# A change to a kernel

A Trainium2 kernel in raw Bass. Each change is traced through the code before it is run; then its result is given, and at the end why.

## The inputs

From the reference program:

~~~python
kernel_name = 'mk_cond_seq_d4_seqx_r8_e497c7'
~~~

The reference program's inputs, by name, type and shape:

~~~text
x: float32 [4, 256, 128]
cond_1024: float32 [4, 128]
mask_BxSxSx11_ik0: int32 [4, 256, 256, 11]
L0_cond_W_mod: float32 [128, 768]
L0_cond_b_mod: float32 [768]
L0_cond_W_qkv: float32 [128, 3072]
L0_cond_W_out: float32 [1024, 128]
L0_cond_b_out: float32 [128]
L0_cond_W1: float32 [128, 512]
L0_cond_b1: float32 [512]
L0_cond_W2: float32 [512, 128]
L0_cond_b2: float32 [128]
L1_cond_W_self: float32 [128, 256]
L1_cond_b_self: float32 [128]
L1_cond_w_bias: float32 [11]
L1_cond_b_bias: float32 []
L1_cond_Wq: float32 [2, 128, 128]
L1_cond_bq: float32 [2, 128]
L1_cond_Wk: float32 [2, 128, 128]
L1_cond_bk: float32 [2, 128]
L1_cond_Wout: float32 [2, 16, 8, 128]
L1_cond_bout: float32 [2, 128]
L2_cond_ln_g: float32 [128]
L2_cond_ln_b: float32 [128]
L2_cond_Wg: float32 [128, 128]
L2_cond_bg: float32 [128]
L2_cond_Wb: float32 [128, 128]
L2_cond_bb: float32 [128]
L2_cond_Wqkv: float32 [384, 128]
L2_cond_bqkv: float32 [384]
L2_cond_Wp: float32 [128, 128]
L2_cond_bp: float32 [128]
L2_cond_W1: float32 [512, 128]
L2_cond_b1: float32 [512]
L2_cond_W2: float32 [128, 512]
L2_cond_b2: float32 [128]
L3_cond_Wqkv: float32 [128, 384]
L3_cond_Wproj: float32 [128, 128]
L3_cond_bproj: float32 [128]
L3_cond_W1: float32 [128, 512]
L3_cond_b1: float32 [512]
L3_cond_W2: float32 [512, 128]
L3_cond_b2: float32 [128]
L3_cond_g1: float32 [128]
L3_cond_be1: float32 [128]
L3_cond_g2: float32 [128]
L3_cond_be2: float32 [128]
L3_cond_Wada: float32 [128, 768]
L3_cond_bada: float32 [768]
~~~

## The kernel

This version passes the check below. Parts that the changes do not touch are left out, as marked.

~~~python
import math
from contextlib import ExitStack
import concourse.bass as bass
from concourse import mybir
ALU = mybir.AluOpType
ACT = mybir.ActivationFunctionType
AX_X = mybir.AxisListType.X
F32 = mybir.dt.float32
BF16 = mybir.dt.bfloat16
I32 = mybir.dt.int32
B, T, D = 4, 256, 128
ROOMS = 2
H_ROOMS = 3
NT = T // 128
H = 16
DH0 = 64
DH = D // H
FF = 512
FC = FF // 128
NG, NL = 20, 11
# ... lines 21 to 30 left out
    at, out = 0, {}
# ... lines 32 to 43 left out
GH = 4
GROUPS = H // GH
ST_LAG = GH + 2
# ... lines 47 to 50 left out
STACK_ROWS = 9 * DH
W_PARTS = 4
SHIFT_ROW = 96
# ... lines 54 to 58 left out
PARTS = 3
COPIES = PARTS * DH
HEADS_PER_O = {0: 2, 2: 4, 3: 4}
EXP_SCALE = {0: float(DH0) ** -0.5, 2: 1.0, 3: float(DH) ** -0.5}
L1_UNITS = 2 * NT
L1_START = 8
L1_MASK, L1_MAX, L1_EXP, L1_SUM = 1, 2, 3, 4
# ... lines 66 to 72 stand in the diff
def urgency(phase):
    name, *args = phase
# ... lines 75 to 78 left out
    return {"edges": 6, "late mods": 7, "layer1": 5, "norm": 8, "qkv": 9, "mlp": 9}[name]
LIGHT = sorted([("late mods",)] + [(name, b) for name in ("edges", "layer1") for b in range(B)]
               + [("norm", name, b) for name in ("0a", "0b", "2a", "2b", "3a", "3b") for b in range(B)]
               + [("project", *a) for a in ATTENTIONS] + [("qkv", layer, b) for layer in (2, 3) for b in range(B)]
# ... lines 83 to 87 left out
TICKS = {"late mods": 2, "norm": FM_TICK + 2, "edges": 8, "gv": H // 2 + 2 * NT + 1, "attention": 2 * STEPS, "project": len(PROJECT_CHUNKS[0]) + 1,
# ... lines 89 to 91 left out
U_BASE = {a: H * n for n, a in enumerate(ATTENTIONS)}
G_BASE = {a: GROUPS * n for n, a in enumerate(ATTENTIONS)}
O_BASE = {a: sum(H // HEADS_PER_O[x[0]] for x in ATTENTIONS[:n]) for n, a in enumerate(ATTENTIONS)}
FIRST_LATE = B * H
FIRST_LATE_G = B * GROUPS
def pt_slot(u):
# ... lines 98 to 105 stand in the diff
SCORE_TICKS = 2 * H - 1
EDGE_TICKS = 24
def schedule():
    order, ticks, ended = [], {}, {}
    step = 0
    def tick(phase):
# ... lines 112 to 152 left out
    def next_light():
        latest = next(reversed([p for p in ticks if p in LIGHT and p not in SIDE]), None)
        if latest and latest not in ended:
# ... lines 156 to 262 left out
        for key in ("nz", "sf", "q1", "kv1"):
# ... lines 264 to 266 left out
        for tick in range(L1_TICKS):
# ... lines 268 to 284 left out
W_BANK_OF = {key: int(key[0] in SIDE_KEYS or (key[0] == "ff" and key[2] == 1)) for key in WORK}
IN_BANK = [[key for key in WORK if W_BANK_OF[key] == n] for n in range(2)]
def cond_seq_kernel(nc, x_t, adj, w0, wqk0, w1, w2, w3, wp2, wproj3, vecs, rows, out_t):
    with ExitStack() as ctx:
        def sb(name, shape, dt=F32):
            return ctx.enter_context(nc.sbuf_tensor(name, shape, dt))
        def sem(name):
            return ctx.enter_context(nc.semaphore(name))
# ... lines 293 to 323 left out
        qk0 = big[:, :, :].rearrange("p r (c s t) -> p r c s t", c=H // 2, s=2)
        stacks = big[:, :, :].bitcast(BF16).rearrange("p r (s h t) -> p r s h t", s=2, h=H)
        room = sb("room", [128, ROOMS, NT * H * DH0])
        wqk0s = room[:, 0, :].rearrange("p (h n) -> p h n", h=H)
        v0 = room[:, :, :].rearrange("p r (t n) -> p r t n", t=NT)
        room3 = sb("room3", [128, ROOMS, H * T // 2])
        qk0b = room3[:, :, :].bitcast(BF16).rearrange("p r (c s t) -> p r c s t", c=H // 2, s=2)
        parts = room3[:, :, 0:3 * T].bitcast(BF16).rearrange("p r (n s t) -> p r n s t", s=2, n=PARTS)
        rest = room3[:, :, 3 * T:5 * T].rearrange("p r (s t) -> p r s t", s=2)
        oT = sb("oT", [128, ROOMS, 8, T])
        vpad = sb("vpad", [128, H_ROOMS, NT, H, 32])
# ... lines 335 to 344 left out
        wT = sb("wT", [128, 2, 4 * D])
# ... lines 346 to 354 left out
        aff = room4[:, :].rearrange("p (i h m) -> p i h m", i=L1_UNITS, h=H)
# ... lines 356 to 365 left out
        arec = sb("arec", [128, L1_UNITS, H])
        wgt = sb("wgt", [128, 2, H, 32])
        psum = ctx.enter_context(nc.psum_tensor("psum", [128, 8, 512], F32))
        S_BANK, ST_BANK, O_BANK, W_BANK = 0, 2, 4, 6
        scratch = nc.dram_tensor("scratch", [ROOMS, 2, PARTS, DH, H * T], BF16).ap()
# ... lines 371 to 380 left out
        more_consts = sem("more_consts")
# ... lines 382 to 388 left out
        def col(at, name, i=0, n=1):
            return vec[:, VEC_AT[name][0] + i:VEC_AT[name][0] + i + n]
        with nc.Block() as block:
            @block.sync
            def _(sp):
                mod0 = slice(*W0_AT["mod"])
                sp.dma_start(vec[:], vecs).then_inc(first_in, 16)
                sp.dma_start(w0s[:, mod0], w0[:, mod0]).then_inc(first_in, 16)
                sp.dma_start(xT[:, 0, :], x_t[0]).then_inc(x_loaded[0], 16)
                for s in range(2):
                    sp.dma_start(wqk0s[s * DH0:(s + 1) * DH0], wqk0[:, s]).then_inc(wqk_in, 16)
                for b in range(1, B):
                    sp.dma_start(xT[:, b, :], x_t[b]).then_inc(x_loaded[b], 16)
                sp.dma_start(w0s[:, mod0.stop:], w0[:, mod0.stop:]).then_inc(w0_in, 16)
                sp.dma_start(wbias[:], rows[0:1, D:D + NL + 1].broadcast_to([128, NL + 1])).then_inc(wbias_in, 16)
                sp.dma_start(w1s[:], w1).then_inc(weights_in, 16)
                sp.dma_start(w2s[:], w2).then_inc(weights_in, 16)
                sp.dma_start(w3s[:], w3).then_inc(weights_in, 16)
                sp.dma_start(bv2[:], rows[0:1, 0:D].broadcast_to([128, D])).then_inc(weights_in, 16)
# ... lines 408 to 427 left out
            def _(dve):
# ... lines 429 to 437 left out
                nc.vector.tensor_tensor(silu[:, 0, :], silu[:, 2, :], col(0, "cond", 0, B), ALU.mult).then_inc(silu_ready, 1)
# ... lines 439 to 481 left out
        part2_ready = sem("part2_ready")
        part3_ready = sem("part3_ready")
# ... lines 484 to 490 stand in the diff
        negm_hi = sem("negm_hi")
        m2_ready = sem("m2_ready")
# ... lines 493 to 495 left out
        st_full = sem("st_full")
# ... lines 497 to 517 left out
        arec_ready = sem("arec_ready")
        wgt_ready = sem("wgt_ready")
# ... lines 520 to 522 left out
        def bank(key):
            return psum[:, W_BANK + W_BANK_OF[key], :]
        def wait_full(eng, key):
            eng.wait_ge(work_full[W_BANK_OF[key]], IN_BANK[W_BANK_OF[key]].index(key) + 1)
        read_by = {}
        def wait_free(pe, key):
            keys = IN_BANK[W_BANK_OF[key]]
# ... lines 530 to 548 left out
        with nc.Block() as block:
            @block.sync
            def _(sp):
                for b in range(B):
                    if b >= ROOMS:
                        sp.wait_ge(cond_step, 7 * (b - ROOMS) + 4)
                    for n in range(NT):
                        nodes = slice(n * 128, (n + 1) * 128)
                        sp.dma_start(adj_s[:, b % ROOMS, 0, n, :].rearrange("p (m l) -> p m l", l=NL),
                                     adj[b, nodes, 0:NG, :]).then_inc(adj_loaded[b], 16)
                        sp.dma_start(adj_s[:, b % ROOMS, 1, n, :].rearrange("p (m l) -> p m l", l=NL),
                                     adj[b, 0:NG, nodes, :].rearrange("m p l -> p m l")).then_inc(adj_loaded[b], 16)
                sp.wait_ge(pads_zero, 2)
                for src, dst in ((wp2, wpad[2]), (wproj3, wpad[3])):
                    by_j = src.rearrange("(g j d) n -> j d g n", g=4, j=4)
# ... lines 564 to 591 stand in the diff
                sp.wait_ge(out_stored, 16 * B)
            @block.gpsimd
            def _(pool):
                zeros = [0]
                latest = {}
                def attention(layer, b):
                    for i in range(STEPS):
                        yield
                        if 0 <= i - ST_LAG < H and layer == 0:
# ... lines 601 to 604 left out
                            nc.gpsimd.tensor_tensor(pairsum[:, u % SUM_RING, :], pt[:, pt_slot(u), 0:T],
                                                    pt[:, pt_slot(u), T:2 * T], ALU.add
                                                    ).then_inc(pairsum_ready, 1)
                            latest[pairsum_ready] = u + 1
                        g = mT_step(layer, i)
                        if g is not None and layer != 0:
                            at = G_BASE[layer, b] + g
# ... lines 612 to 618 stand in the diff
                        half = {ST_LAG + H // 2: 0, ST_LAG + H: 1}.get(i)
                        if layer == 0 and b >= B - ROOMS and half is not None:
                            for signal, value in latest.items():
                                pool.wait_ge(signal, value)
                            pool.wait_ge(st_full, U_BASE[layer, b] + (half + 1) * H // 2)
                            for n in range(2):
                                at = (2 * half + n) * H * T // 4
                                nc.gpsimd.memset(big[64:128, b % ROOMS, at:at + H * T // 4], 0.0
                                                 ).then_inc(stack_zero, 1)
                            zeros[0] += 2
                            pool.wait_ge(stack_zero, zeros[0])
# ... lines 630 to 636 stand in the diff
                                pool.wait_ge(stack_sel, latest[stack_sel])
                        yield
                def layer1(b):
                    first = L1_UNITS * b
                    for _ in range(L1_START):
                        yield
                    for tick in range(L1_TICKS):
                        i = tick - L1_MASK
                        if 0 <= i < L1_UNITS:
                            pool.wait_ge(aff_masked, first + i + 1)
# ... lines 647 to 649 left out
                            bias = bias1[:, b, d, t * NG:(t + 1) * NG].unsqueeze(1).broadcast_to([128, H, NG])
                            nc.gpsimd.tensor_tensor(aff[:, i], aff[:, i], bias, ALU.add).then_inc(aff_biased, 1)
                            latest[aff_biased] = first + i + 1
                        w = tick - L1_MAX
                        if 0 <= w < L1_UNITS:
                            pool.wait_ge(amax_ready, first + w + 1)
                            pool.wait_ge(aff_biased, first + w + 1)
                            nc.gpsimd.tensor_tensor(aff[:, w], aff[:, w],
# ... lines 658 to 672 stand in the diff
                        yield
                    gb = {"0a": GB0A, "0b": GB0B, "2a": GB2, "2b": SH2, "3a": GB3A, "3b": GB3B}[name]
                    updates = x_before(("norm", name, b))
# ... lines 676 to 679 left out
                    nc.gpsimd.tensor_scalar(xb[:, b], xT[:, b], mod(gb, b), None, ALU.add).then_inc(xb_ready, 1)
                    latest[xb_ready] = NORMS.index(("norm", name, b)) + 1
                def qkv(layer, b):
                    a = QKVS.index(("qkv", layer, b))
                    for _ in range(4):
                        yield
                    pool.wait_ge(rest_ready, 2 * (a + 1))
# ... lines 687 to 693 stand in the diff
                def step(ins):
                    done[0] += 1
                    ins.then_inc(more_step, 1)
                    pool.wait_ge(more_step, done[0])
                step(nc.gpsimd.memset(sel[:], 0.0))
                for at in (0, GH, DH0, DH0 + GH, SHIFT_ROW, SHIFT_ROW + GH):
                    step(nc.gpsimd.affine_select(out=sel[:], in_=sel[:], compare_op=ALU.not_equal, fill=1.0, base=-at,
                                                 pattern=[[-1, GH], [0, 128]], channel_multiplier=1))
# ... lines 702 to 721 left out
                nc.gpsimd.memset(wgt[:], 0.0).then_inc(more_consts, 1)
# ... lines 723 to 726 left out
            def _(act):
# ... lines 728 to 747 left out
                def gv(b):
# ... lines 749 to 752 left out
                    for n in range(H // 2):
                        yield
                        act.wait_ge(g_ready, H // 2 * b + n + 1)
                        nc.scalar.copy(qk0b[:, b % ROOMS, n], qk0[:, b % ROOMS, n]).then_inc(gb_ready, 1)
                    for t in range(NT):
                        if b >= ROOMS:
                            act.wait_ge(pt_used, U_BASE[0, b - ROOMS] + H)
                        act.wait_ge(v_full, 2 * (NT * b + t) + 1)
                        nc.scalar.copy(v0[:, b % ROOMS, t, 0:512], s_bank("V by act", t, b)).then_inc(v_by_act, 1)
                        yield
                        yield
                def attention(layer, b):
                    width = NT * T if layer != 3 else T + 128
                    for i in range(STEPS):
                        yield
                        g = mT_step(layer, i)
                        if g is not None:
# ... lines 770 to 772 left out
                            if layer == 0:
                                nc.scalar.copy(mT[:, at % 2, :], rows).then_inc(mT_ready, 1)
                            else:
                                if at - 2 >= FIRST_LATE_G:
                                    act.wait_ge(mT_spread, at - 2 - FIRST_LATE_G + 1)
                                nc.scalar.copy(mT[SHIFT_ROW:128, at % 2, :], rows[SHIFT_ROW:128]).then_inc(mT_ready, 1)
                        if 0 <= i - ST_LAG < H:
                            u = U_BASE[layer, b] + i - ST_LAG
                            act.wait_ge(st_full, u + 1)
# ... lines 782 to 788 left out
                        if o is not None:
                            o += O_BASE[layer, b]
                            if layer == 0:
                                act.wait_ge(pt_used, U_BASE[layer, b] + i - O_LAG + 1)
# ... lines 793 to 815 left out
                def layer1(b):
                    first = L1_UNITS * b
# ... lines 818 to 833 left out
                    for tick in range(L1_TICKS):
                        w = tick - L1_EXP
                        if 0 <= w < L1_UNITS:
                            act.wait_ge(aff_shifted, first + w + 1)
                            nc.scalar.activation(aff[:, w], aff[:, w], ACT.Exp).then_inc(aff_exp, 1)
                        if tick in L1_COPY:
# ... lines 840 to 844 left out
                            nc.scalar.copy(wT[:, w % 2, :], bank(key)).then_inc(wT_ready, 1)
                            read_by[key] = (wT_ready, first + w + 1)
                        yield
                def qkv(layer, b):
                    a = QKVS.index(("qkv", layer, b))
                    yield
                    if a < ROOMS:
                        act.wait_ge(s_full, U_BASE[ATTENTIONS[B + a - ROOMS]] + H)
                    else:
                        for p in range(PARTS):
                            act.wait_ge(part_in_dram[p], 16 * 2 * (a - ROOMS + 1))
# ... lines 856 to 868 stand in the diff
            def _(dve):
                xb_at = [0] * B
                def gated(key, b, gate, x_updates):
                    wait_full(dve, key)
                    dve.wait_ge(xb_ready, xb_at[b])
                    nc.vector.scalar_tensor_tensor(out=xT[:, b], in0=bank(key)[:, 0:T], scalar=mod(gate, b),
                                                   in1=xb[:, b], op0=ALU.mult, op1=ALU.add
# ... lines 876 to 909 left out
                def gv(b):
# ... lines 911 to 914 left out
                    for n in range(H // 2):
                        if b >= ROOMS and n == 0:
                            dve.wait_ge(st_full, U_BASE[0, b - ROOMS] + H)
# ... lines 918 to 921 left out
                    for t in range(NT):
                        yield
                        if b >= ROOMS:
                            dve.wait_ge(pt_used, U_BASE[0, b - ROOMS] + H)
                        dve.wait_ge(v_full, 2 * (NT * b + t) + 2)
                        nc.vector.tensor_copy(v0[:, b % ROOMS, t, 512:1024], s_bank("V by dve", t, b)).then_inc(v_by_dve, 1)
                        yield
                def attention(layer, b):
                    for i in range(STEPS):
                        for h in score_heads(layer, i):
# ... lines 932 to 943 left out
                            if j == GH - 1:
                                dve.wait_ge(max_done, u + 1)
                                if at >= 2:
                                    dve.wait_ge(mT_full, at - 1)
# ... lines 948 to 954 stand in the diff
                                if layer == 0:
                                    halves = m2[:, g].rearrange("p q (r c) -> p q r c", r=2)
                                    hi, lo = halves[:, :, :, 0:GH], halves[:, :, :, GH:2 * GH]
                                    neg = negm[:, g, 0:NT].unsqueeze(2).broadcast_to([128, NT, 2, GH])
                                else:
                                    hi = m2[:, g, :, SHIFT_ROW:SHIFT_ROW + GH]
                                    lo = m2[:, g, :, SHIFT_ROW + GH:SHIFT_ROW + 2 * GH]
# ... lines 962 to 964 left out
                                nc.vector.tensor_tensor(lo, neg, hi, ALU.subtract).then_inc(m2_ready, 1)
                        o = o_at(layer, i)
                        if o is not None and layer != 0:
                            o += O_BASE[layer, b]
                            dve.wait_ge(pt_used, U_BASE[layer, b] + i - O_LAG + 1)
                            nc.vector.stream_shuffle(rden[:, o % 2, :], psum[:, O_BANK + o % 2, 0:T], [DH] * 32
                                                     ).then_inc(sums_ready, 1)
                        yield
                        o = o_at(layer, i - 1)
                        if o is not None:
# ... lines 975 to 981 stand in the diff
                    for _ in PROJECT_CHUNKS[layer]:
                        yield
# ... lines 984 to 1018 left out
                def edges(b):
# ... lines 1020 to 1025 left out
                    for d in range(2):
                        yield
                        nc.vector.tensor_tensor(adj_w[:, d], adj_m[d], wb, ALU.mult).then_inc(adjw_ready, 1)
                    for d in range(2):
                        yield
                        nc.vector.tensor_reduce(cond1[:, d], adj_m[d], AX_X, ALU.add).then_inc(cond_step, 1)
                    for d in range(2):
                        yield
                        dve.wait_ge(adjw_ready, 2 * b + d + 1)
                        nc.vector.tensor_reduce(vb1[:, d], adj_w[:, d], AX_X, ALU.add).then_inc(cond_step, 1)
# ... lines 1036 to 1046 left out
                def layer1(b):
                    first = L1_UNITS * b
# ... lines 1049 to 1079 left out
                    for tick in range(L1_TICKS):
                        if tick in L1_ADD:
# ... lines 1082 to 1086 left out
                            nc.vector.tensor_tensor(sfb[:, t * 128:(t + 1) * 128], bank(key)[:, 0:128],
                                                    sfb[:, t * 128:(t + 1) * 128], ALU.add).then_inc(y1_sum, 1)
                            read_by[key] = (y1_sum, NT * b + t + 1)
                        i = tick - L1_MASK
                        if 0 <= i < L1_UNITS:
# ... lines 1092 to 1094 left out
                            nc.vector.tensor_tensor(aff[:, i], bank(("s1", i, b))[:, 0:H * NG].rearrange(
                                "p (h m) -> p h m", h=H), keep, ALU.mult).then_inc(aff_masked, 1)
                            read_by["s1", i, b] = (aff_masked, first + i + 1)
                        w = tick - L1_MAX
                        if 0 <= w < L1_UNITS:
                            dve.wait_ge(aff_biased, first + w + 1)
                            nc.vector.tensor_reduce(amax[:, w, :], aff[:, w], AX_X, ALU.max).then_inc(amax_ready, 1)
                        w = tick - L1_SUM
                        if 0 <= w < L1_UNITS:
                            dve.wait_ge(aff_exp, first + w + 1)
# ... lines 1105 to 1110 stand in the diff
                                                           op0=ALU.max, op1=ALU.add).then_inc(x_ready, 1)
                        yield
                def qkv(layer, b):
                    a = QKVS.index(("qkv", layer, b))
                    qk, v = ("qk", layer, b), ("v", layer, b)
                    yield
                    yield
                    dve.wait_ge(part1_ready, 2 * (a + 1))
# ... lines 1119 to 1127 stand in the diff
                    yield
                    wait_full(dve, v)
                    vroom = a % H_ROOMS
                    if a >= H_ROOMS:
                        dve.wait_ge(pt_used, U_BASE[ATTENTIONS[B + a - H_ROOMS]] + H)
                    for t in range(NT):
                        src = bank(v)[:, t * D:(t + 1) * D].rearrange("p (h d) -> p h d", h=H)
                        if layer == 2:
                            ins = nc.vector.tensor_tensor(vpad[:, vroom, t, :, 0:DH], src,
# ... lines 1137 to 1144 left out
            def _(pe):
# ... lines 1146 to 1196 left out
                def attention(layer, b):
                    hpo = HEADS_PER_O[layer]
                    if layer != 0:
                        a = QKVS.index(("qkv", layer, b))
                        vroom = a % H_ROOMS
                    g_base, u_base, o_base = G_BASE[layer, b], U_BASE[layer, b], O_BASE[layer, b]
                    def scores(h):
# ... lines 1204 to 1210 stand in the diff
                                ins = nc.tensor.matmul(bk[:, q * T:(q + 1) * T], lhs, keys, start=True, stop=True)
                            else:
                                at = q * 128
                                nc.tensor.matmul(bk[:, at:at + (q + 1) * 128], lhs, keys[:, 0:(q + 1) * 128],
# ... lines 1215 to 1218 left out
                    def score_pair(pair):
                        pe.wait_ge(gb_ready, H // 2 * b + pair[0] // 2 + 1)
                        for h in pair:
                            wait_s_bank_free(pe, "s", u_base + h)
                        for q in range(NT):
# ... lines 1224 to 1231 stand in the diff
                        wait_s_bank_free(pe, "mT", g_base + g)
                        pe.wait_ge(m2_ready, g_base + g + 1)
# ... lines 1234 to 1238 left out
                    def scores_t(h):
                        u = u_base + h
                        g, j = g_base + h // GH, h % GH
                        bk = psum[:, ST_BANK + u % 2, :]
                        pe.wait_ge(pt_ready, u - 1)
# ... lines 1244 to 1250 stand in the diff
                            ins = nc.tensor.matmul(dst, lhs, rhs[:, q0:T], start=True, stop=(layer == 2))
                            if layer == 3:
                                ins = nc.tensor.matmul(bk[:, at:at + 128], identb[:], mask_kq[:], start=False, stop=True)
                        ins.then_inc(st_full, 1)
                    def turned_pair(pair):
                        u = u_base + pair[0]
                        g = g_base + pair[0] // GH
# ... lines 1258 to 1260 left out
                        if pair[0] % GH == 0:
                            pe.wait_ge(mT_ready, g + 1)
                        if u == 0:
                            pe.wait_ge(more_consts, 1)
                        for k in range(NT):
# ... lines 1266 to 1273 stand in the diff
                                                       sel[half, h % GH, :], mT[half, g % 2, :], start=False, stop=True)
                                if k == NT - 1:
                                    ins.then_inc(st_full, 1)
                    def values(heads):
                        m = 128 // hpo
                        q0 = 128 if layer == 3 else 0
                        if heads[0] == 0 and layer == 0:
                            pe.wait_ge(v_by_act, NT * (b + 1))
                            pe.wait_ge(v_by_dve, NT * (b + 1))
                        if heads[0] == 0 and layer != 0:
                            pe.wait_ge(vpad_ready, NT * (a + 1))
                        o = o_base + heads[0] // hpo
                        bk = psum[:, O_BANK + o % 2, :]
                        if heads[0] % hpo == 0 and o >= 2:
                            pe.wait_ge(o_done, o - 1)
                        pe.wait_ge(pt_ready, u_base + heads[-1] + 1)
# ... lines 1290 to 1296 stand in the diff
                                                 start=(k == 0), stop=(k == NT - 1))
                                if k == NT - 1 and layer != 0:
# ... lines 1299 to 1301 left out
                        pe.wait_ge(pairsum_ready, u_base + heads[-1] + 1)
                        for h in heads:
                            at = m * (h % hpo)
                            u = u_base + h
                            nc.tensor.matmul(bk[at:at + m, T:2 * T], ones[:, 0:m],
# ... lines 1307 to 1315 stand in the diff
                        elif heads:
                            scores(i)
# ... lines 1318 to 1323 left out
                        heads = turned_heads(layer, i)
# ... lines 1325 to 1349 left out
                def project(layer, b):
# ... lines 1351 to 1355 left out
                    w = (w0s[:, W0_AT["out"][0]:W0_AT["out"][1]].rearrange("p (c n) -> p c n", c=8) if layer == 0
                         else wpad[layer])
# ... lines 1358 to 1364 stand in the diff
                        yield
                def mlp(layer, b):
# ... lines 1367 to 1380 left out
                    for c in range(FC):
                        pe.wait_ge(ff_ready, FC * MLPS.index(("mlp", layer, b)) + c + 1)
# ... lines 1383 to 1386 left out
                def layer1(b):
                    first = L1_UNITS * b
# ... lines 1389 to 1426 left out
                    for tick in range(L1_TICKS):
                        if tick in L1_Y:
# ... lines 1429 to 1431 left out
                            pe.wait_ge(wT_ready, first + 2 * t + 2)
# ... lines 1433 to 1449 left out
                        if tick in L1_TURN:
# ... lines 1451 to 1453 left out
                            pe.wait_ge(wgt_ready, first + w + 1)
# ... lines 1455 to 1527 left out
~~~

## The check

Each version is built for the chip and then run in the instruction-level simulator with its race detector on. The run must end, and the outputs must be finite and agree with the reference within bounds. A version can fail by a data race, a semaphore race, a deadlock, NaN or inf, wrong values, a read of memory that it has not written, or a refusal by the build. The simulator fills memory that was never written with NaN and refuses most reads of bytes that still belong to an earlier tile.

## Change 1, to the kernel above

~~~diff
--- before.py
+++ after.py
@@ -66,7 +66,7 @@
 L1_WEIGHTS, L1_TURN, L1_COPY = [4, 5, 8, 10], [5, 7, 10, 12], [6, 8, 11, 13]
 L1_Y, L1_ADD = [9, 14], [10, 15]
 L1_TICKS = L1_ADD[-1] + 1
-ATTENTIONS = [(0, b) for b in range(B)] + [(2, 0), (2, 1), (2, 2), (3, 0), (2, 3), (3, 1), (3, 2), (3, 3)]
+ATTENTIONS = [(layer, b) for layer in (0, 2, 3) for b in range(B)]
 HEAVY = [phase for layer, b in ATTENTIONS for phase in ([("gv", b)] if layer == 0 else []) + [("attention", layer, b)]]
 FEEDS = {"0b": ("mlp", 0), "2a": ("qkv", 2), "3a": ("qkv", 3), "3b": ("mlp", 3)}
 NEEDS = {"0b": ("project", 0), "2a": ("layer1",), "2b": ("project", 2), "3a": ("norm", "2b"), "3b": ("project", 3)}
@@ -98,8 +98,6 @@
     return u % PT_RING if u < FIRST_LATE else (u - FIRST_LATE + PT_RING) % PT_LATE_RING
 def pt_before(u):
     return next((v for v in range(u - 1, -1, -1) if pt_slot(v) == pt_slot(u)), None)
-def room_of(layer, b):
-    return ATTENTIONS.index((layer, b)) % ROOMS
 SIDE = [("edges", b) for b in range(B)] + [("layer1", b) for b in range(B)]
 def mT_step_of(layer, group):
     return GH * (group + 1) - (layer == 0)
@@ -484,7 +482,7 @@
         part_in_dram = [sem(f"part{p}_in_dram") for p in range(PARTS)]
         stack_zero = sem("stack_zero")
         stack_sel = sem("stack_sel")
-        stack_ready = sem("stack_ready")
+        stack_ready = [[sem(f"stack{r}_half{half}_ready") for half in range(2)] for r in range(ROOMS)]
         s_full = sem("s_full")
         max_done = sem("max_done")
         max_joined = sem("max_joined")
@@ -564,28 +562,32 @@
                     for j in range(4):
                         sp.dma_start(dst[32 * j:32 * j + DH, :, :], by_j[j]).then_inc(pads_in, 16)
                 for a, (_, layer, b) in enumerate(QKVS):
-                    r = room_of(layer, b)
+                    r = b % ROOMS
                     if a >= ROOMS:
-                        sp.wait_ge(stack_ready, 16 * 2 * PARTS * (a - ROOMS + 1))
+                        for half in range(2):
+                            sp.wait_ge(stack_ready[r][half], 16 * 2 * PARTS * (a // ROOMS))
                     for p in range(PARTS):
                         sp.wait_ge((part1_ready, part2_ready, part3_ready)[p], (2, 1, 1)[p] * (a + 1))
                         for s in range(2):
                             sp.dma_start(scratch[r, s, p].rearrange("d (h t) -> h d t", h=H), parts[:, r, p, s]
                                          ).then_inc(part_in_dram[p], 16)
-                    if a < ROOMS:
-                        sp.wait_ge(stack_zero, 4 * a + 2)
-                    else:
-                        sp.wait_ge(st_full, U_BASE[ATTENTIONS[B + a - ROOMS]] + H)
-                    for p in range(PARTS):
-                        sp.wait_ge(part_in_dram[p], 16 * 2 * (a + 1))
-                        copies = scratch[r, 0, p].unsqueeze(0).broadcast_to([PARTS, DH, H * T])
-                        sp.dma_start(stacks[COPIES * p:COPIES * (p + 1), r, 0].rearrange("c h t -> c (h t)"), copies
-                                     ).then_inc(stack_ready, 16)
-                    if a < ROOMS:
-                        sp.wait_ge(stack_zero, 4 * a + 4)
-                    for o in range(PARTS):
-                        sp.dma_start(stacks[COPIES * o:COPIES * (o + 1), r, 1].rearrange("c h t -> c (h t)"),
-                                     scratch[r, 1].rearrange("p d n -> (p d) n")).then_inc(stack_ready, 16)
+                    for half in range(2):
+                        heads, at = slice(half * H // 2, (half + 1) * H // 2), half * H * T // 2
+                        if a < ROOMS:
+                            sp.wait_ge(stack_zero, 4 * a + 2)
+                        else:
+                            sp.wait_ge(st_full, U_BASE[ATTENTIONS[B + a - ROOMS]] + (half + 1) * H // 2)
+                        for p in range(PARTS):
+                            sp.wait_ge(part_in_dram[p], 16 * 2 * (a + 1))
+                            copies = scratch[r, 0, p, :, at:at + H * T // 2].unsqueeze(0).broadcast_to([PARTS, DH, H * T // 2])
+                            sp.dma_start(stacks[COPIES * p:COPIES * (p + 1), r, 0, heads].rearrange("c h t -> c (h t)"), copies
+                                         ).then_inc(stack_ready[r][half], 16)
+                        if a < ROOMS:
+                            sp.wait_ge(stack_zero, 4 * a + 4)
+                        for o in range(PARTS):
+                            sp.dma_start(stacks[COPIES * o:COPIES * (o + 1), r, 1, heads].rearrange("c h t -> c (h t)"),
+                                         scratch[r, 1, :, :, at:at + H * T // 2].rearrange("p d n -> (p d) n")
+                                         ).then_inc(stack_ready[r][half], 16)
                 for b in range(B):
                     sp.wait_ge(x_ready, x_after("mlp", 3, b))
                     sp.dma_start(out_t[b], xT[:, b, :]).then_inc(out_stored, 16)
@@ -612,7 +614,7 @@
                             for signal, value in latest.items():
                                 pool.wait_ge(signal, value)
                             pool.wait_ge(mT_ready, at + 1)
-                            nc.gpsimd.tensor_copy(stacks[SHIFT_ROW:128, room_of(layer, b), 0, GH * g:GH * (g + 1), :],
+                            nc.gpsimd.tensor_copy(stacks[SHIFT_ROW:128, b % ROOMS, 0, GH * g:GH * (g + 1), :],
                                                   mT[SHIFT_ROW:128, at % 2, :].unsqueeze(1).broadcast_to(
                                                       [128 - SHIFT_ROW, GH, T])).then_inc(mT_spread, 1)
                             pool.wait_ge(mT_spread, at - FIRST_LATE_G + 1)
@@ -630,7 +632,7 @@
                             if half == 1:
                                 by_half = sel[SHIFT_ROW:128].unsqueeze(2).broadcast_to([128 - SHIFT_ROW, GH, NT, 128])
                                 for g in range(GROUPS):
-                                    keys = stacks[SHIFT_ROW:128, room_of(layer, b), 1, GH * g:GH * (g + 1), :]
+                                    keys = stacks[SHIFT_ROW:128, b % ROOMS, 1, GH * g:GH * (g + 1), :]
                                     nc.gpsimd.tensor_copy(keys.rearrange("p h (n t) -> p h n t", n=NT), by_half
                                                           ).then_inc(stack_sel, 1)
                                 latest[stack_sel] = GROUPS * (b - (B - ROOMS) + 1)
@@ -658,15 +660,6 @@
                                                     amax[:, w, :].unsqueeze(2).broadcast_to([128, H, NG]),
                                                     ALU.subtract).then_inc(aff_shifted, 1)
                             latest[aff_shifted] = first + w + 1
-                        if tick in L1_WEIGHTS:
-                            w = L1_WEIGHTS.index(tick)
-                            pool.wait_ge(arec_ready, first + w + 1)
-                            if w >= 2:
-                                wait_full(pool, ("wT", w - 2, b))
-                            nc.gpsimd.tensor_tensor(wgt[:, w % 2, :, 0:NG], aff[:, w],
-                                                    arec[:, w, :].unsqueeze(2).broadcast_to([128, H, NG]),
-                                                    ALU.mult).then_inc(wgt_ready, 1)
-                            latest[wgt_ready] = first + w + 1
                         yield
                 def norm(name, b):
                     for _ in range(3):
@@ -687,7 +680,7 @@
                     pool.wait_ge(part2_ready, a + 1)
                     if a >= ROOMS:
                         pool.wait_ge(part_in_dram[2], 16 * 2 * (a - ROOMS + 1))
-                    nc.gpsimd.tensor_tensor(parts[:, room_of(layer, b), 2], rest[:, room_of(layer, b)], parts[:, room_of(layer, b), 1],
+                    nc.gpsimd.tensor_tensor(parts[:, b % ROOMS, 2], rest[:, b % ROOMS], parts[:, b % ROOMS, 1],
                                             ALU.subtract).then_inc(part3_ready, 1)
                     latest[part3_ready] = a + 1
                 done = [0]
@@ -856,13 +849,13 @@
                     key = ("qk", layer, b)
                     wait_full(act, key)
                     for s, name in enumerate("qk"):
-                        nc.scalar.activation(parts[:, room_of(layer, b), 0, s], bank(key)[:, s * T:(s + 1) * T], ACT.Identity,
+                        nc.scalar.activation(parts[:, b % ROOMS, 0, s], bank(key)[:, s * T:(s + 1) * T], ACT.Identity,
                                              bias=col(0, f"b{name}2") if layer == 2 else zero[:, 0:1]
                                              ).then_inc(part1_ready, 1)
                     yield
                     yield
                     act.wait_ge(rest_ready, 2 * (a + 1))
-                    nc.scalar.copy(parts[:, room_of(layer, b), 1], rest[:, room_of(layer, b)]).then_inc(part2_ready, 1)
+                    nc.scalar.copy(parts[:, b % ROOMS, 1], rest[:, b % ROOMS]).then_inc(part2_ready, 1)
                 nc.scalar.preload_act_table_set(EXP_LN_SET)
                 walk(dict(norm=norm, gv=gv, attention=attention, mlp=mlp, layer1=layer1, qkv=qkv), light_first=True)
             @block.vector
@@ -948,7 +941,7 @@
                                 if at == 0:
                                     dve.wait_ge(more_consts, 1)
                                 if layer == 3:
-                                    late = GROUPS * [a for a in ATTENTIONS if a[0] == 3].index((layer, b)) + h // GH + 1
+                                    late = at - G_BASE[3, 0] + 1
                                     nc.vector.tensor_tensor(negm[:, g, 1], negm[:, g, 1], negm[:, g, 2], ALU.min
                                                             ).then_inc(max_joined, 1)
                                     dve.wait_ge(max_joined, late)
@@ -975,7 +968,7 @@
                             c = o
                             o += O_BASE[layer, b]
                             dve.wait_ge(rden_ready, o + 1)
-                            nc.vector.tensor_tensor(oT[:, room_of(layer, b), c, :], psum[:, O_BANK + o % 2, 0:T],
+                            nc.vector.tensor_tensor(oT[:, b % ROOMS, c, :], psum[:, O_BANK + o % 2, 0:T],
                                                     rden[:, o % 2, :], ALU.mult).then_inc(o_done, 1)
                         yield
                 def project(layer, b):
@@ -1105,6 +1098,16 @@
                             nc.vector.tensor_reduce(asum[:, w, :], aff[:, w], AX_X, ALU.add).then_inc(asum_ready, 1)
                             dve.wait_ge(asum_ready, first + w + 1)
                             nc.vector.reciprocal(arec[:, w, :], asum[:, w, :]).then_inc(arec_ready, 1)
+                        if tick in L1_WEIGHTS:
+                            w = L1_WEIGHTS.index(tick)
+                            dve.wait_ge(arec_ready, first + w + 1)
+                            if w >= 2:
+                                wait_full(dve, ("wT", w - 2, b))
+                            elif first + w == 0:
+                                dve.wait_ge(more_consts, 1)
+                            nc.vector.tensor_tensor(wgt[:, w % 2, :, 0:NG], aff[:, w],
+                                                    arec[:, w, :].unsqueeze(2).broadcast_to([128, H, NG]),
+                                                    ALU.mult).then_inc(wgt_ready, 1)
                         if tick == L1_TICKS - 1:
                             dve.wait_ge(y1_sum, NT * (b + 1))
                             nc.vector.scalar_tensor_tensor(out=xT[:, b], in0=sfb[:], scalar=0.0, in1=xT[:, b],
@@ -1119,9 +1122,9 @@
                     if a >= ROOMS:
                         dve.wait_ge(part3_ready, a - ROOMS + 1)
                     for s, name in enumerate("qk"):
-                        nc.vector.scalar_tensor_tensor(out=rest[:, room_of(layer, b), s], in0=bank(qk)[:, s * T:(s + 1) * T],
+                        nc.vector.scalar_tensor_tensor(out=rest[:, b % ROOMS, s], in0=bank(qk)[:, s * T:(s + 1) * T],
                                                        scalar=col(0, f"b{name}2") if layer == 2 else zero[:, 0:1],
-                                                       in1=parts[:, room_of(layer, b), 0, s], op0=ALU.add, op1=ALU.subtract
+                                                       in1=parts[:, b % ROOMS, 0, s], op0=ALU.add, op1=ALU.subtract
                                                        ).then_inc(rest_ready, 1)
                     read_by[qk] = (rest_ready, 2 * (a + 1))
                     yield
@@ -1204,7 +1207,7 @@
                         u = u_base + h
                         bk = s_bank("s", u)
                         wait_s_bank_free(pe, "s", u)
-                        keys, qs = stacks[0:STACK_ROWS, room_of(layer, b), 1, h], stacks[0:STACK_ROWS, room_of(layer, b), 0, h]
+                        keys, qs = stacks[0:STACK_ROWS, b % ROOMS, 1, h], stacks[0:STACK_ROWS, b % ROOMS, 0, h]
                         for q in range(NT):
                             lhs = qs[:, q * 128:(q + 1) * 128]
                             if layer != 3:
@@ -1224,8 +1227,8 @@
                             for h in pair:
                                 half = slice(DH0 * (h % 2), DH0 * (h % 2 + 1))
                                 ins = nc.tensor.matmul(s_bank("s", u_base + h)[:, q * T:(q + 1) * T],
-                                                       qk0b[half, room_of(layer, b), h // 2, 0, q * 128:(q + 1) * 128],
-                                                       qk0b[half, room_of(layer, b), h // 2, 1, :], start=True, stop=True)
+                                                       qk0b[half, b % ROOMS, h // 2, 0, q * 128:(q + 1) * 128],
+                                                       qk0b[half, b % ROOMS, h // 2, 1, :], start=True, stop=True)
                                 if q == NT - 1:
                                     ins.then_inc(s_full, 1)
                     def shift_rows(g):
@@ -1244,7 +1247,7 @@
                         if j == 0:
                             pe.wait_ge(mT_spread, g - FIRST_LATE_G + 1)
                         for k in range(NT):
-                            lhs, rhs = stacks[:, room_of(layer, b), 1, h, k * 128:(k + 1) * 128], stacks[:, room_of(layer, b), 0, h]
+                            lhs, rhs = stacks[:, b % ROOMS, 1, h, k * 128:(k + 1) * 128], stacks[:, b % ROOMS, 0, h]
                             q0 = k * 128 if layer == 3 else 0
                             at = k * T
                             dst = bk[:, at:at + T - q0]
@@ -1266,8 +1269,8 @@
                             for h in pair:
                                 half = slice(DH0 * (h % 2), DH0 * (h % 2 + 1))
                                 nc.tensor.matmul(psum[:, ST_BANK + h % 2, k * T:(k + 1) * T],
-                                                 qk0[half, room_of(layer, b), h // 2, 1, k * 128:(k + 1) * 128],
-                                                 qk0[half, room_of(layer, b), h // 2, 0, :], start=True, stop=False)
+                                                 qk0[half, b % ROOMS, h // 2, 1, k * 128:(k + 1) * 128],
+                                                 qk0[half, b % ROOMS, h // 2, 0, :], start=True, stop=False)
                             for h in pair:
                                 half = slice(DH0 * (h % 2), DH0 * (h % 2 + 1))
                                 ins = nc.tensor.matmul(psum[:, ST_BANK + h % 2, k * T:(k + 1) * T],
@@ -1290,7 +1293,7 @@
                         for k in range(NT):
                             for h in heads:
                                 at = m * (h % hpo)
-                                lhs = v0[:, room_of(layer, b), k, h * DH0:(h + 1) * DH0] if layer == 0 else vpad[:, vroom, k, h, :]
+                                lhs = v0[:, b % ROOMS, k, h * DH0:(h + 1) * DH0] if layer == 0 else vpad[:, vroom, k, h, :]
                                 qk = k * q0
                                 ins = nc.tensor.matmul(bk[at:at + m, qk:T], lhs,
                                                  pt[:, pt_slot(u_base + h), k * T:(k + 1) * T - qk],
@@ -1307,9 +1310,11 @@
                                              pairsum[:, u % SUM_RING, :], start=True, stop=True
                                              ).then_inc(pt_used, 1)
                     if layer != 0:
-                        pe.wait_ge(stack_ready, 16 * 2 * PARTS * (a + 1))
+                        pe.wait_ge(stack_ready[a % ROOMS][0], 16 * 2 * PARTS * (a // ROOMS + 1))
                         pe.wait_ge(stack_sel, GROUPS * min(a + 1, ROOMS))
                     for i in range(STEPS):
+                        if i == H // 2 and layer != 0:
+                            pe.wait_ge(stack_ready[a % ROOMS][1], 16 * 2 * PARTS * (a // ROOMS + 1))
                         heads = score_heads(layer, i)
                         if len(heads) == 2:
                             score_pair(heads)
@@ -1358,7 +1363,7 @@
                     for first, last in PROJECT_CHUNKS[layer]:
                         pe.wait_ge(o_done, O_BASE[layer, b] + last)
                         for c in range(first, last):
-                            ins = nc.tensor.matmul(bank(key)[:, 0:T], w[:, c, :], oT[:, room_of(layer, b), c, :],
+                            ins = nc.tensor.matmul(bank(key)[:, 0:T], w[:, c, :], oT[:, b % ROOMS, c, :],
                                                    start=(c == 0), stop=(c == chunks - 1))
                         if last == chunks:
                             done(ins, key)
~~~

### Trace

1. Hunks in order.
 - `ATTENTIONS` becomes layer-major, and `room_of` is dropped.
 - `stack_ready` becomes four semaphores [room][half].
 - The SP loop stores scratch as before, then loads `stacks` in two halves of 8 heads.
 - Pool, ACT, DVE and PE uses of `room_of(layer, b)` become `b % ROOMS` (stacks, parts, rest, oT, qk0, qk0b, v0).
 - The `wgt` multiply leaves Pool for DVE.
 - `late` gets a new formula.
 - PE waits on half 0 before the steps and on half 1 at `i == H // 2`.

2. Room renaming. The new list is (0,0..3),(2,0..3),(3,0..3). The index of (layer, b) is 4k+b, so index % 2 = b % 2: (2,0) is 4 → 0, (2,3) is 7 → 1, (3,1) is 9 → 1. Rooms still alternate attention by attention. Every printed use of `room_of` is replaced. The left-out lines cannot be searched.

3. Does `a` still match the attention order? The `QKVS` definition is left out. Waits such as `U_BASE[ATTENTIONS[B + a - ROOMS]] + H` need `QKVS` in attention order. If it follows `ATTENTIONS`, a=4 is (3,0) and its predecessor in the room is ATTENTIONS[6] = (2,2), room 0, as required. For `vpad`, a=3 reuses vroom 0 and waits on ATTENTIONS[4], which is a=0. No printed line contradicts that order.

4. Counts on `stack_ready[r][half]`. Each trip posts 3 DMAs for s=0 and 3 for s=1, 16 each, so 96 = `16 * 2 * PARTS`. For a=0, PE waits 96*(0+1); for a=2, 192; for a=7 in room 1, 96*4 = 384, after four trips. SP before rewriting scratch waits 96*(a//2): 96 at a=2 and 288 at a=7. That is all earlier loads in that room and half. Can a later trip's increments fill an earlier wait? No: trip a+2 issues nothing on that semaphore until SP has seen the previous full total. This also fits the Trainium skill's DMA page, where only the full increment means the data landed.

5. Loads for a<2. Region `big` as BF16 is (s h t): s=0 fills the first 2048 fp32 columns and s=1 the rest. Pool zeroes the first two quarters (`half` 0, stack_zero 4a+2), then the last two (4a+4). SP in half 0 waits 4a+2 before s=0 and 4a+4 before s=1; in half 1 both are already met. Pool's memsets follow `st_full` at U_BASE+8 and U_BASE+16, so the layer-0 reads of `qk0` precede them. Rows 0–63, which are not zeroed, are ordered by the same chain.

6. Loads for a>=2: is a half overwritten while PE reads it? Half 0 waits `st_full` at U_BASE+8 of the previous user of the room. `scores(h)` and `scores_t(h)` are the printed stack readers; scores of a head precede its turned scores on PE, and the skill's TensorE page has MATMULs completing in program order, so heads 0–7 are finished. Half 1 waits +16. PE may still be reading heads 8–15 when half 0 lands: free ranges [0,2048) and [4096,6144) against [2048,4096) and [6144,8192), disjoint. Pool's shift rows are partitions 96–127; the DMA writes 0–71.

7. Reading side. `scores(i)` at i=0..7 uses heads 0–7 under the half-0 wait. At i=8 the half-1 wait comes before `scores(8)`. `scores_t` of a head follows its scores and group shift, so heads from 8 on come after i=8. Can PE block for ever at i=8? SP's half 1 needs only the previous user's `st_full` (a>=2), earlier in PE order, or `stack_zero` (a<2), already met for half 0, and `part_in_dram`, already met for half 0. No cycle.

8. Shapes. `scratch[r, 0, p, :, at:at+2048]` broadcasts to [3, 8, 2048] against 24 x 2048. `scratch[r, 1, ...]` merges p and d, because the p stride is 8 rows of 4096: [24, 2048]. `heads` is 0:8 then 8:16, contiguous with t, so the destination merge holds. `at` is 0 or 2048. Three extra semaphores are small against the 256 on the core, of which some are reserved; the full total cannot be formed.

9. The `wgt` move: removed Pool waits were `arec_ready` and wT full; the memset of `wgt` was covered by Pool's waits on its own later instructions, such as the one on `aff_biased`. DVE has `arec_ready` and `wait_full` for w>=2, and `elif first + w == 0: dve.wait_ge(more_consts, 1)`. The memset covers both slots, and w=1 follows w=0 on DVE, so the cross-engine write order is covered.

10. Inputs on DVE. Tick 4: sum w=0 waits `aff_exp`, reciprocal increments `arec_ready`, then the multiply waits first+1. Tick 5 does the same for w=1. w=2 and w=3 run at ticks 8 and 10, their sums done at ticks 6 and 7. The completion wait also covers the skill's warning that same-engine read-after-write is not safe unaided.

11. Slot reuse. w=2 at tick 8 waits wT 0, turned by PE at tick 5; w=3 at tick 10 waits wT 1, from tick 7. What guards w=0 of the next b, which has no wT wait? DVE's tick-15 add takes y1 from a bank that PE fills after `wT_ready` of first+2t+2, which follows wT 2 and 3; DVE also waits `y1_sum`. So it is ordered.

12. Other effects. The next b's `aff` mask is on DVE behind that same chain. `latest[wgt_ready]` vanishes from Pool, but Pool no longer writes `wgt` after its memset, so that wait protected nothing remaining. PE's `wgt_ready` wait keeps its count with one incrementing engine. Operands are SBUF, all starting at partition 0.

13. `late`: `at` is the global group, as `if at == 0` and `mT_full, at - 1` show. Layer 3 is now contiguous, so `at - G_BASE[3, 0] + 1` gives 1 for (3,0) group 0 and 16 for (3,3) group 3, matching one increment of `max_joined` per group.

14. Schedule. Layer-major order gives layer 3 later needs than the interleaved list, and phases are placed by the same generator; its body is left out, so no fault can be shown there. The riskiest new access is the half-0 overwrite of `stacks` during the previous attention, closed by `sp.wait_ge(st_full, U_BASE[...] + (half + 1) * H // 2)`. The forecast is that the check passes, with remaining doubt in the unseen `QKVS` and schedule lines.

Verdict before the run: it passes the check (chance of passing: 85 in 100).

### Result

The version passed the check. It also gave the right result on a Trainium2 chip.

## Why change 1 passed

A near version failed with a semaphore race:

~~~text
SemaphoreRace: SP (I-216) increments semaphore 155:stack_ready1 from 96 to 112 and is not ordered after PE (I-5771)'s wait for it >= 96, which can be met by SP (I-185) (incremented it to 16), SP (I-187) (incremented it to 32), SP (I-189) (incremented it to 48), SP (I-191) (incremented it to 64), SP (I-192) (incremented it to 80), SP (I-193) (incremented it to 96) and also by SP (I-187) (incremented it to 32), SP (I-189) (incremented it to 48), SP (I-191) (incremented it to 64), SP (I-192) (incremented it to 80), SP (I-193) (incremented it to 96) and this update: on hardware the wait may pass after either.
~~~

From that version to this one (the hunks that bear on the fault; 16 others are left out):

~~~diff
--- before.py
+++ after.py
@@ -485,5 +483,5 @@
         stack_zero = sem("stack_zero")
         stack_sel = sem("stack_sel")
-        stack_ready = [sem(f"stack_ready{half}") for half in range(2)]
+        stack_ready = [[sem(f"stack{r}_half{half}_ready") for half in range(2)] for r in range(ROOMS)]
         s_full = sem("s_full")
         max_done = sem("max_done")
@@ -565,8 +563,8 @@
                         sp.dma_start(dst[32 * j:32 * j + DH, :, :], by_j[j]).then_inc(pads_in, 16)
                 for a, (_, layer, b) in enumerate(QKVS):
-                    r = room_of(layer, b)
+                    r = b % ROOMS
                     if a >= ROOMS:
                         for half in range(2):
-                            sp.wait_ge(stack_ready[half], 16 * 2 * PARTS * (a - ROOMS + 1))
+                            sp.wait_ge(stack_ready[r][half], 16 * 2 * PARTS * (a // ROOMS))
                     for p in range(PARTS):
                         sp.wait_ge((part1_ready, part2_ready, part3_ready)[p], (2, 1, 1)[p] * (a + 1))
@@ -584,5 +582,5 @@
                             copies = scratch[r, 0, p, :, at:at + H * T // 2].unsqueeze(0).broadcast_to([PARTS, DH, H * T // 2])
                             sp.dma_start(stacks[COPIES * p:COPIES * (p + 1), r, 0, heads].rearrange("c h t -> c (h t)"), copies
-                                         ).then_inc(stack_ready[half], 16)
+                                         ).then_inc(stack_ready[r][half], 16)
                         if a < ROOMS:
                             sp.wait_ge(stack_zero, 4 * a + 4)
@@ -590,5 +588,5 @@
                             sp.dma_start(stacks[COPIES * o:COPIES * (o + 1), r, 1, heads].rearrange("c h t -> c (h t)"),
                                          scratch[r, 1, :, :, at:at + H * T // 2].rearrange("p d n -> (p d) n")
-                                         ).then_inc(stack_ready[half], 16)
+                                         ).then_inc(stack_ready[r][half], 16)
                 for b in range(B):
                     sp.wait_ge(x_ready, x_after("mlp", 3, b))
@@ -1313,9 +1311,9 @@
                                              ).then_inc(pt_used, 1)
                     if layer != 0:
-                        pe.wait_ge(stack_ready[0], 16 * 2 * PARTS * (a + 1))
+                        pe.wait_ge(stack_ready[a % ROOMS][0], 16 * 2 * PARTS * (a // ROOMS + 1))
                         pe.wait_ge(stack_sel, GROUPS * min(a + 1, ROOMS))
                     for i in range(STEPS):
                         if i == H // 2 and layer != 0:
-                            pe.wait_ge(stack_ready[1], 16 * 2 * PARTS * (a + 1))
+                            pe.wait_ge(stack_ready[a % ROOMS][1], 16 * 2 * PARTS * (a // ROOMS + 1))
                         heads = score_heads(layer, i)
                         if len(heads) == 2:
~~~

The easiest place to break is the count that PE waits on while SP is already loading the next attention's stacks. In the near version both rooms share `stack_ready[half]`. The first late attention (a=0) posts six loads of 16 on half 1, making 96. PE waits for that 96 only at `i == H // 2`. SP's guard stands under `if a >= ROOMS`, so a=1 can post on the same semaphore before PE's wait has passed and before a=0's six loads have all landed.

The message shows exactly this. I-216 raises 96 to 112, and the wait could be met without I-185, by I-187 to I-193 "and this update". PE could then pass with one of its own loads missing. I-216 is a=1's first half-1 load: a=0's six posts end at 96, and I-216 is the seventh, raising 96 to 112.

Here a=0 and a=1 post on different semaphores, `stack_ready[r][half]`. The next trip on one of them is a+2, behind `sp.wait_ge(stack_ready[r][half], 16 * 2 * PARTS * (a // ROOMS))`: at a=2 SP first sees 96, so every earlier load has landed and no later one can stand in for it.

The kernel before the change shared one semaphore but waited for it at the start of the attention. Likely a=1's inputs were produced behind that wait; the schedule lines are left out.

The trace in hindsight. The forecast was right. Step 4 decided it: 96 for a=0, 192 for a=2, 384 for a=7, and SP's guard of 96 at a=2 and 288 at a=7 all recount. It closes the near version's fault: the only posts before a full total belong to the same trip. Step 14 ranks the half-0 overwrite as riskiest, although the near version failed on the count that step 4 closed. Steps 3 and 14 rested on the left-out `QKVS` and schedule lines, and step 2 could not search left-out lines for `room_of`; the pass settles these doubts for this build. Step 11's slot reuse and step 13's values 1 to 16 also recount.

To carry over. When a change splits a load and moves one consumer wait later, check for each DMA semaphore whether the next trip can post before the earlier total has been reached. If it can, its increments may replace a missing one, so where a wait counts only the earlier total, the trips need separate semaphores or a wait between them.
